# A change to a kernel

A Trainium2 kernel in raw Bass. Each change is traced through the code before it is run; then its result is given, and at the end why.

## The inputs

From the reference program:

~~~python
kernel_name = 'mk_seq_postln_d2_jaxref_r8_0f54eb'
~~~

The reference program's inputs, by name, type and shape:

~~~text
L0_attn_x: float32 [1, 2048, 128]
L0_attn_W_dkv: float32 [128, 32]
L0_attn_W_uk: float32 [32, 512]
L0_attn_W_uv: float32 [32, 512]
L0_attn_W_dq: float32 [128, 64]
L0_attn_W_uq: float32 [64, 512]
L0_attn_W_qr: float32 [64, 256]
L0_attn_W_kr: float32 [128, 32]
L0_attn_W_out: float32 [512, 128]
L0_attn_idx_wq: float32 [128, 256]
L0_attn_idx_wk: float32 [128, 64]
L0_attn_idx_w: float32 [4]
L0_attn_raw_delta: float32 [16]
L0_ffn_w_router: float32 [128, 32]
L0_ffn_w_gate: float32 [32, 128, 128]
L0_ffn_w_up: float32 [32, 128, 128]
L0_ffn_w_down: float32 [32, 128, 128]
L1_attn_gate_W: float32 [1152, 128]
L1_attn_value_W: float32 [128, 128]
L1_attn_gamma: float32 [128]
L1_attn_beta: float32 [128]
L1_ffn_Wg: float32 [8, 128]
L1_ffn_W1: float32 [8, 128, 88]
L1_ffn_W3: float32 [8, 128, 88]
L1_ffn_W2: float32 [8, 88, 128]
L1_ffn_Ws1: float32 [128, 176]
L1_ffn_Ws3: float32 [128, 176]
L1_ffn_Ws2: float32 [176, 128]
~~~

## The kernel

This version passes the check below. Parts that the changes do not touch are left out, as marked.

~~~python
from contextlib import ExitStack
import numpy as np
import concourse.bass as bass
from concourse import mybir
F32 = mybir.dt.float32
BF16 = mybir.dt.bfloat16
F16 = mybir.dt.float16
U32 = mybir.dt.uint32
ALU = mybir.AluOpType
ACT = mybir.ActivationFunctionType
P = 128
L = 2048
D = 128
NT = L // P
CKV, CQ = 32, 64
NH, DH, DR = 8, 64, 32
HALF = DR // 2
NIH = 4
KTS, LW = 96, 64
# ... lines 20 to 22 left out
QB = 16
NB = P // QB
GPB = 4
NG = NB * GPB
WIN = QB + LW
NS = P + WIN
PAD = LW
BIG = 1.0e30
LOW = -3.0e38
E0, C0 = 32, 80
# ... lines 33 to 35 left out
NXB = 4
NEW = 5
ONE_HOT = (1, 2, 3, 4)
KTM = max(ONE_HOT, default=0) + 1
KW = 3 * DR
# ... lines 41 to 47 stand in the diff
FIXED = LW // QB
WARM_TILE, WARM_K, WARM_P, WARM_T = 10, 2, 1, 0
# ... lines 50 to 57 left out
WR = 32
CH = 512
# ... lines 60 to 67 left out
def ring_order(n):
    return sum(1 for m in range(n) if m // NB not in ONE_HOT)
def gathered(o):
    return 64 * (o // RING + (1 if o % RING >= FIXED else 0))
def hot_order(n):
    return sum(1 for m in range(n) if m // NB in ONE_HOT)
# ... lines 74 to 76 left out
def hot_tiles(n):
    return sum(key_tiles(m) for m in range(n) if m // NB in ONE_HOT)
def chunk_base(t):
    return sum(chunks_of(u) for u in range(t))
N0, N1 = -2 * NB, NT * NB + 2 * NB + 3
STAGES = {"add": (1, 0, 1), "norm_scale": (2, 0, 1), "normalize": (3, 0, 1), "x1_t": (5, 1, 2), "x1_copy": (6, 1, 2),
          "router": (7, 1, 2), "route": (8, 1, 2), "gate_exp": (9, 1, 2), "cumulate": (9, 1, 2), "count": (10, 1, 2),
          "place": (10, 0, 2)}
WARM_TAIL = {1: 3, 2: 3, 3: 3, 4: 3, 5: 3, 6: 3, 8: 2, 9: 2, 10: 1, 12: 1, 14: 2, 15: 1}
def stage_step(stage, t):
    step, last_but_one, last = STAGES[stage]
    return NB * (t + 2) + step - (last if t == NT - 1 else last_but_one if t == NT - 2 else 0)
TILE_AT = {stage: {stage_step(stage, t): t for t in range(NT)} for stage in STAGES}
# ... lines 90 to 146 left out
C_ID = 0
# ... lines 148 to 155 left out
C_ONES = C_RS + HALF
# ... lines 157 to 193 left out
def program(nc, dram, out):
    with ExitStack() as ctx:
        def sb(name, shape, dt=F32):
            return ctx.enter_context(nc.sbuf_tensor(name, shape, dt))
        def sem(name):
            return ctx.enter_context(nc.semaphore(name))
# ... lines 200 to 207 left out
        ident = cst[:, C_ID:C_ID + P]
        ones = cst[:, C_ONES:C_ONES + P]
# ... lines 210 to 226 left out
        w_q = sb("w_q", [CQ, 2 * NH * DR])
        w_vo = sb("w_vo", [2 * CKV, NH // 2, D])
        w_i = sb("w_i", [P, NIH])
        w_router = sb("w_router", [P, E0])
        kiT = sb("kiT", [P, L])
        qiT = sb("qiT", [P, 2, L])
        cq_region = sb("cq_region", [P, L])
        cqT = cq_region[0:CQ, :]
        klocT = sb("klocT", [P, PAD + L])
# ... lines 236 to 255 left out
        Q = sb("Q", [P, 2, P, NH])
        KT = sb("KT", [P, 2, GPB, P])
        S = sb("S", [P, 2, NS])
# ... lines 259 to 261 left out
        ot_region = sb("ot_region", [P, 2 * NB * QB * NH])
# ... lines 263 to 270 left out
        x1 = sb("x1", [P, 4, D])
        x1T = sb("x1T", [P, P])
# ... lines 273 to 277 left out
        onehot = sb("onehot", [P, E0])
        ohsum = sb("ohsum", [P, E0])
        rjunk = sb("rjunk", [P, E0])
        gm = sb("gm", [P, NT])
        slot_in = sb("slot_in", [P, NT], U32)
# ... lines 283 to 289 stand in the diff
        key_part = [v.bitcast(BF16).rearrange("p (t n) -> p t n", t=KTM) for v in
                    (kmu_flat[:, 0:parts], kmu_flat[:, parts:2 * parts], zrow[:, 0:parts])]
        rank_t = zrow[:, parts:parts + NSEL]
        key_rest = zrow[:, parts + NSEL:parts + NSEL + KTM * (DR + CKV)].rearrange("p (t n) -> p t n", t=KTM)
# ... lines 294 to 312 left out
        psK = ctx.enter_context(nc.psum_tensor("psK", [P, CH], F32))
        psX = ctx.enter_context(nc.psum_tensor("psX", [P, CH], F32))
        psS = [ctx.enter_context(nc.psum_tensor(f"psS{i}", [P, CH], F32)) for i in range(2)]
        psP = ctx.enter_context(nc.psum_tensor("psP", [P, CH], F32))
        psI = [ctx.enter_context(nc.psum_tensor(f"psI{i}", [P, CH], F32)) for i in range(2)]
        psM = ctx.enter_context(nc.psum_tensor("psM", [P, CH], F32))
        PX = psX[:, 0:P]
# ... lines 320 to 335 stand in the diff
                             dram[w][EG * k:EG * (k + 1)].rearrange("e h f -> h e f")).then_inc(s_we[k % NEW], 16)
        def rotary_angles(eng, link, tmp, tables):
# ... lines 338 to 354 left out
        ring_block = [n for n in range(NT * NB) if n // NB not in ONE_HOT]
        hot_block = [n for n in range(NT * NB) if n // NB in ONE_HOT]
# ... lines 357 to 386 left out
        with nc.Block() as block:
            @block.sync
            def _(sp):
# ... lines 390 to 426 left out
                def load_indices(t, b):
# ... lines 428 to 430 left out
                        sp.wait_ge(s["oh"], hot_tiles(n - 1 if b >= 1 else NB * ONE_HOT[m // NB - 1] + NB - 1))
                    else:
                        sp.wait_ge(s["lrot"], 2)
                    sp.wait_ge(s["ix_w"], 64 * (m // NB + 1))
                    row = idx_rows[m // NB, QB * b:QB * (b + 1), :].rearrange("q r -> (q r)")
                    sp.dma_start(idx_all[m % 2], row.partition_broadcast(P)).then_inc(s_ib[m % 2], 16)
                for t in range(NT):
                    if t in ONE_HOT:
# ... lines 439 to 445 stand in the diff
                        src = bass.AP(val_rows_h, 4 * QB * CKV, [[CKV, WIN], [QB * CKV, NB - 4], [1, CKV]])
                        sp.dma_start(V[:, 0, 4:, :], src).then_inc(s["v_ld"], 16)
                    else:
                        src = bass.AP(val_rows_h, P * t * CKV, [[CKV, WIN], [QB * CKV, NB], [1, CKV]])
                        sp.wait_ge(s["v_ld"], 16 * (4 + t))
# ... lines 451 to 454 left out
                    if t + 1 in ONE_HOT:
                        o = ONE_HOT.index(t + 1)
                        sp.wait_ge(s["idx_ready"], t + 2)
# ... lines 458 to 478 stand in the diff
            @block.gpsimd
            def _(pool):
                pool.memset(zrow[:, :], 0.0).then_inc(s["zeroed"], 1)
                pool.memset(ohsum[:, :], 0.0).then_inc(s["zeroed"], 1)
# ... lines 483 to 495 left out
                for t in range(NT):
                    if t not in ONE_HOT:
                        pool.wait_ge(s["idx_ready"], t + 1)
                        for g in range(FIXED * GPB if t == 0 else 0, NG):
                            o = ring_order(NB * t + g // GPB)
                            if g % GPB == 0 and o == ring_clear:
                                pool.wait_ge(s["lT"], NT)
                                pool.wait_ge(s["val_out"], 32)
                                pool.wait_ge(s["kb"], 7)
                            if g % GPB == 0 and o == RING_G:
                                pool.wait_ge(s["kproj"], 4 * CHUNKS)
                                pool.wait_ge(s["kv_mm"], 2)
# ... lines 508 to 514 stand in the diff
                                ring[o % RING][:, g % GPB, DR:], None, key_rows,
                                bass.IndirectOffsetOnAxis(ap=idx[:, t, g:g + 1], axis=0),
                            ).then_inc(s_g[o % RING], 16)
# ... lines 518 to 525 left out
            def _(pe):
                warm_w = cst[:, C_TRI:C_TRI + P // 2].bitcast(BF16)
                warm_x = cst[:, C_TRI:C_TRI + P].bitcast(BF16)[:, None, :].to_broadcast([P, 2, 2 * P])
                def keep_warm(ps, count):
                    for _ in range(count):
                        pe.matmul(ps[:, :].rearrange("p (a n) -> p a n", a=2), warm_w, warm_x, start=True, stop=True,
                                  skip_group_check=True)
                def index_pair(t, u):
                    c, pair = u // 2, u % 2
                    w = min(CH, keys_of(t) - CH * c)
                    m = 2 * chunk_base(t) + u
                    if m == 0:
                        pe.wait_ge(s["kproj_cp"], 4)
                    else:
# ... lines 540 to 547 stand in the diff
                    for i, (lhs, rows) in enumerate(((w_idxk[:, :], P), (w_idxq[:, 0:P], P), (w_idxq[:, P:2 * P], P),
                                                     (w_dq[:, :], CQ))):
# ... lines 550 to 556 left out
                for h in range(2):
                    for i in range(8):
                        t = 8 * h + i
                        mm = pe.matmul([psS[0], psM][h][:, 64 * i:64 * i + 64], xT[:, P * t:P * (t + 1)], w_kv[:, :],
                                       start=True, stop=True, skip_group_check=True)
# ... lines 562 to 568 stand in the diff
                pe.wait_ge(s["ld_late"], 16 * 7)
                for h in range(NH):
                    mm = pe.matmul(psP[0:CQ, CKV * h:CKV * (h + 1)], w_uqT[:, h, :], w_ukT[:, h, :],
                                   start=True, stop=True, skip_group_check=True)
                mm.then_inc(s["w_mm"], 1)
                for j in range(2):
                    pe.wait_ge(s["w_cp"], 1 + j)
                    for h in range(4):
                        at = CKV * (h % 2)
                        mm = pe.matmul(psP[at:at + CKV, D * (h // 2):D * (h // 2 + 1)], w_uvT[:, 4 * j + h, :],
                                       w_out[:, 4 * j + h, :], start=True, stop=True, skip_group_check=True)
                    mm.then_inc(s["w_mm"], 1)
                def q_project(t):
                    if t == 0:
                        pe.wait_ge(s["w_cp"], 3)
                        pe.wait_ge(s["kproj_cp"], 4 * CHUNKS)
                        pe.wait_ge(s["lat_row"], 4)
# ... lines 586 to 593 stand in the diff
                        pe.wait_ge(s["qf_a"], 3 * (t + 1))
                    else:
# ... lines 596 to 607 stand in the diff
                        pe.wait_ge(s["lT_cp"], NT // 4)
                    keep_warm(psK, WARM_TILE if b == 2 else WARM_K)
# ... lines 610 to 616 stand in the diff
                    pe.wait_ge(s["kb"], 7)
                    for kt in range(kts):
                        o = hot_tiles(n) + kt
                        pe.wait_ge(s["oh"], o + 1)
                        for part in range(3):
# ... lines 622 to 633 stand in the diff
                                 ident[0:NSEL, 0:NSEL]).then_inc(s["w_mm"], 1)
                def scores(n):
                    t, b = divmod(n, NB)
                    if n >= 2:
                        pe.wait_ge(s["s_min"], n - 1)
                    if n >= 2 and (n - 2) // NB in ONE_HOT:
# ... lines 640 to 648 stand in the diff
                        values_transpose(n)
                    ps = psS[n % 2]
                    qb = Q[:, t % 2, QB * b:QB * (b + 1), :].rearrange("p q h -> p (q h)")
                    for j in range(GPB):
# ... lines 653 to 660 stand in the diff
                    if n >= 2:
                        pe.wait_ge(s["o_cp"], n - 1)
                    if n // NB not in ONE_HOT:
                        keep_warm(psP, WARM_P if n + LAG_T < NT * NB else WARM_T)
# ... lines 665 to 671 stand in the diff
                    pe.wait_ge(s["v_ld"], 16 * (5 + t))
                    if n >= 1:
                        pe.wait_ge(s["o_cp"], n)
                    o = psP[0:CKV, 2 * P:3 * P]
                    pe.matmul(o, V[:, t % 2, b, :], PT[0:WIN, n % 2, P:2 * P], start=True, stop=False,
                              skip_group_check=True)
                    if t in ONE_HOT:
                        pe.wait_ge(s["vs_cp"], hot_order(n) + 1)
                    for j in range(GPB):
                        rows = vs[hot_order(n) % NVS][:, j, :] if t in ONE_HOT \
                            else ring[ring_order(n) % RING][:, j, 2 * DR:]
# ... lines 683 to 689 stand in the diff
                        pe.wait_ge(s["bn"], 3 * t)
# ... lines 691 to 725 stand in the diff
                                pe.wait_ge(s["lrot"], 2)
                                pe.wait_ge(s["lat_row"], 4)
                                pe.wait_ge(s["zeroed"], 5)
                            if i >= 2:
                                pe.wait_ge(s["lT_cp"], i - 1)
# ... lines 731 to 766 stand in the diff
                        if c == 0 and t >= 2:
                            act.wait_ge(s["topk"], TOP_STEPS * (t - 1))
                        act.wait_ge(s["i_relu"], 2 * m + 1)
                        act.activation(SC[:, t % 2, CH * c:CH * c + w], R[:, (m // 2) % 2, 0, 0:w], ACT.Copy,
                                       scale=w_i[:, 0:1]).then_inc(s["i_first"], 1)
# ... lines 772 to 807 left out
                for j in range(2):
                    act.wait_ge(s["w_mm"], 2 + j)
                    act.activation(w_vo[:, 2 * j:2 * j + 2, :].rearrange("p h d -> p (h d)"), psP[0:2 * CKV, 0:2 * D],
                                   ACT.Copy).then_inc(s["w_cp"], 1)
                def q_softplus(t):
                    act.wait_ge(s["q_chain"], 5 * t + 1)
# ... lines 814 to 820 stand in the diff
                    act.wait_ge(s["q_e"], 2 * t + 1)
                    act.activation(qe[:, :, :, :], qe[:, :, :, :], ACT.Ln, bias=1.0).then_inc(s["q_e"], 1)
                def q_copies(t):
                    act.wait_ge(s["q_chain"], 5 * (t + 1))
                    act.activation(QF[:, :, DR:DR + HALF], QF[:, :, HALF:DR], ACT.Copy).then_inc(s["qf_a"], 1)
# ... lines 826 to 834 stand in the diff
                    act.wait_ge(s["s_min"], n + 1)
# ... lines 836 to 842 stand in the diff
                    act.wait_ge(s["orec"], n + 1)
                    pr = PR[:, n % 4, 0:NS]
                    act.activation(pr, pr, ACT.Copy, scale=rinv[:, n % 2:n % 2 + 1]).then_inc(s["p_nrm"], 1)
# ... lines 846 to 862 stand in the diff
                                   ).then_inc(s["vs_cp"], 1)
                def rank_copy():
                    act.wait_ge(s["w_mm"], 4)
                    act.wait_ge(s["zslots"], 64)
# ... lines 867 to 881 stand in the diff
                    copied.then_inc(s["o_cp"], 1)
                def norm_scale(t):
                    act.wait_ge(s["bn"], 3 * t + 3)
                    act.activation(lnv[:, 0, 0:1], mv[:, 0, 1:2], ACT.Ln,
                                   bias=cst[:, C_EPS:C_EPS + 1]).then_inc(s["ln_a"], 1)
                    act.wait_ge(s["ln_a"], 2 * t + 1)
                    act.activation(lnv[:, 1, 0:1], lnv[:, 0, 0:1], ACT.Exp, scale=-0.5).then_inc(s["ln_a"], 1)
# ... lines 889 to 895 stand in the diff
                    act.activation(rex[:, :], rlog[:, :], ACT.Exp, bias=rsm[:, 0:1],
                                   accum_out=rsm[:, 1:2]).then_inc(s["lg_e"], 1)
                for n in range(N0, N1):
                    st, b = divmod(n, NB)
# ... lines 900 to 905 left out
                    if 0 <= n - LAG_T < NT * NB:
                        p_copy(n - LAG_T)
                    if 0 <= n - LAG_W < NT * NB:
                        o_copy(n - LAG_W)
# ... lines 910 to 916 stand in the diff
                        for i in range(NT // 4):
                            act.wait_ge(s["lT"], 4 * i + 4)
                            act.activation(klocT[2 * DR:, PAD + CH * i:PAD + CH * (i + 1)], [psK, psP][i % 2][2 * DR:, :],
# ... lines 920 to 937 left out
            def _(dve):
# ... lines 939 to 954 left out
                    dve.tensor_tensor(dst, dst, cst[:, m:m + P], ALU.add).then_inc(s["im"], 1)
# ... lines 956 to 966 left out
                            dve.tensor_copy(idx_half[ONE_HOT.index(t)], idxf[:, :]).then_inc(s["topk"], 1)
# ... lines 968 to 970 left out
                        dve.sem_inc(s["idx_ready"], 1)
# ... lines 972 to 1025 left out
                for i, (a, b, op) in enumerate(((m1, m2, ALU.subtract), (m2, m1, ALU.add))):
                    link(dve.tensor_tensor(rtmp[:, 0, :, :], a, ck, ALU.mult))
                    link(dve.tensor_tensor(rtmp[:, 1, :, :], b, sk, ALU.mult))
                    dve.tensor_tensor(lrow[:, :, 3 * DR + HALF * i:3 * DR + HALF * (i + 1)], rtmp[:, 0, :, :],
# ... lines 1030 to 1036 stand in the diff
                                      30.0, None, ALU.min).then_inc(s["q_chain"], 1)
                def q_products(t):
                    dve.wait_ge(s["q_e"], 2 * t + 2)
                    dve.wait_ge(s["qf_a"], 3 * t + 1)
# ... lines 1041 to 1045 left out
                    dve.tensor_tensor(qt[:, :, :, :], mu.to_broadcast([P, 4, NH * 2, HALF]),
                                      rot[:, 0:4, t, None, :].to_broadcast([P, 4, NH * 2, HALF]),
                                      ALU.mult).then_inc(s["q_chain"], 1)
# ... lines 1049 to 1055 stand in the diff
                    dve.tensor_tensor(to[:, :, :, 0:HALF], tc[:, :, :, 0, :], ts[:, :, :, 1, :],
                                      ALU.subtract).then_inc(s["q_chain"], 1)
                    dve.tensor_tensor(to[:, :, :, HALF:DR], ts[:, :, :, 0, :], tc[:, :, :, 1, :],
                                      ALU.add).then_inc(s["q_chain"], 1)
# ... lines 1060 to 1071 left out
                    dve.tensor_tensor(slot[:, :, 0:2 * DR].rearrange("p j (a f) -> p j a f", a=2), mu,
                                      rank.to_broadcast([P, GPB, 2, DR]), ALU.mult).then_inc(s["g_rot"], 1)
# ... lines 1074 to 1090 stand in the diff
                                      ALU.mult).then_inc(s["k_ev"], 1)
                def split_keys():
# ... lines 1093 to 1097 left out
                    dve.tensor_copy(hi, src).then_inc(s["kb"], 1)
                    dve.wait_ge(s["kb"], 2)
                    dve.tensor_tensor(key_rest, src, hi, ALU.subtract).then_inc(s["kb"], 1)
                    dve.wait_ge(s["kb"], 3)
                    dve.tensor_copy(mid, key_rest).then_inc(s["kb"], 1)
                    dve.wait_ge(s["kb"], 4)
                    dve.tensor_tensor(key_rest, key_rest, mid, ALU.subtract).then_inc(s["kb"], 1)
                    dve.wait_ge(s["kb"], 5)
                    dve.tensor_copy(lo, key_rest).then_inc(s["kb"], 1)
                    dve.wait_ge(s["kb"], 6)
                    for v in key_part:
                        ins = dve.tensor_copy(v[:, :, 0:DR], v[:, :, DR:2 * DR])
# ... lines 1110 to 1116 stand in the diff
                    dve.tensor_tensor_reduce(out=S[:, n % 2, :], in0=psS[n % 2][:, 0:NS], in1=cst[:, m:m + NS],
                                             scale=1.0, scalar=3.0e38, op0=ALU.add, op1=ALU.min,
                                             accum_out=nmin[:, n % 2:n % 2 + 1]).then_inc(s["s_min"], 1)
                def row_inverse(n):
                    dve.wait_ge(s["p_exp"], n + 1)
                    if n >= 2:
# ... lines 1123 to 1129 stand in the diff
                    dve.bn_stats(out=stats[:, 0, :], in_=xa[:, :]).then_inc(s["bn"], 1)
                    dve.wait_ge(s["bn"], 3 * t + 2)
                    dve.bn_aggr(out=mv[:, 0, :], in_=stats[:, 0, :]).then_inc(s["bn"], 1)
                def normalize(t):
                    dve.wait_ge(s["ln_a"], 2 * t + 2)
                    if t >= 4:
                        dve.wait_ge(s["x1d"], t - 3)
                        dve.wait_ge(s["x1_cp"], t - 3)
# ... lines 1138 to 1144 stand in the diff
                    dve.wait_ge(s["lg_cp"], t + 1)
                    dve.max(out=r8[:, :], in_=rlog[:, :]).then_inc(s["rt_a"], 1)
                    dve.wait_ge(s["rt_a"], 4 * t + 1)
                    dve.tensor_scalar(rsm[:, 0:1], r8[:, 0:1], -1.0, None, ALU.mult).then_inc(s["rt"], 1)
                    dve.max_index(out=r8i[:, :], in_max=r8[:, :], in_values=rlog[:, :]).then_inc(s["rt"], 1)
                    dve.wait_ge(s["rt"], 5 * t + 2)
                    dve.tensor_copy(rsm[:, 2:3], r8i[:, 0:1]).then_inc(s["rt"], 1)
                    dve.wait_ge(s["rt"], 5 * t + 3)
# ... lines 1153 to 1159 stand in the diff
                                             accum_out=rsm[:, 3:4]).then_inc(s["rte"], 1)
                def place(t):
                    dve.wait_ge(s["rte"], t + 1)
                    dve.wait_ge(s["lg_e"], t + 1)
                    dve.tensor_scalar(rsm[:, 4:5], rsm[:, 3:4], float(C0), None, ALU.is_le).then_inc(s["rt_a"], 1)
# ... lines 1165 to 1168 left out
                    dve.tensor_tensor(gm[:, t:t + 1], rsm[:, 5:6], rsm[:, 4:5], ALU.mult).then_inc(s["plc"], 1)
# ... lines 1170 to 1176 left out
                for n in range(N0, N1):
                    st, b = divmod(n, NB)
# ... lines 1179 to 1215 left out
def second_part(nc, dram, out, ctx, sem, m, k):
    cst, ident, xr, gm, w_ex, s_we = k["cst"], k["ident"], k["xr"], k["gm"], k["w_ex"], k["s_we"]
# ... lines 1218 to 1220 left out
    bank = k["banks"]
# ... lines 1222 to 1241 left out
    def sb(name, shape, dt=F32):
        return ctx.enter_context(nc.sbuf_tensor(name, shape, dt))
# ... lines 1244 to 1253 left out
    oh = sb("oh", [P, 2, TPC, E1])
# ... lines 1255 to 1354 left out
    def second_tensor(pe):
        warm_w = cst[:, C_TRI:C_TRI + P // 2].bitcast(BF16)
        warm_x = cst[:, C_TRI:C_TRI + P].bitcast(BF16)[:, None, :].to_broadcast([P, 2, 2 * P])
        def keep_warm(ps, count):
            for _ in range(count):
                pe.matmul(ps[:, :].rearrange("p (a n) -> p a n", a=2), warm_w, warm_x, start=True, stop=True,
                          skip_group_check=True)
        expert_gate, expert_linear = (bank[2], bank[6]), (bank[3], bank[7])
        def expert_transpose(g):
# ... lines 1364 to 1366 left out
            for e in range(EG):
                mm = pe.transpose(bank[g % 2][:, C0 * e:C0 * (e + 1)], xb[0:C0, g % NXB, e, :],
                                  ident[0:C0, 0:C0])
            mm.then_inc(s["xbt"], 1)
        def expert_up(g):
# ... lines 1372 to 1375 left out
            for e in range(EG):
                mm = pe.matmul(expert_gate[g % 2][:, C0 * e:C0 * (e + 1)], w_ex[g % NEW][:, 0, e, :],
# ... lines 1378 to 1381 left out
            for e in range(EG):
                mm = pe.matmul(expert_linear[g % 2][:, C0 * e:C0 * (e + 1)], w_ex[g % NEW][:, 1, e, :],
                               xbT[:, g % 2, C0 * e:C0 * (e + 1)], start=True, stop=True, skip_group_check=True)
            mm.then_inc(s["up"], 1)
        def expert_down(g):
# ... lines 1387 to 1389 left out
            for e in range(EG):
                mm = pe.matmul(bank[4 + g % 2][0:C0, D * e:D * (e + 1)], hid[:, g % 2, C0 * e:C0 * (e + 1)],
# ... lines 1392 to 1402 left out
        def x2_transpose(c):
# ... lines 1404 to 1406 left out
            for i, t in enumerate(batch(c)):
                mm = pe.transpose(turned[c][:, P * i:P * (i + 1)], x2[:, t, :], ident)
# ... lines 1409 to 1434 left out
        def mixed_transpose(c):
# ... lines 1436 to 1439 left out
            for t in range(TPC):
                mm = pe.transpose(bank[0][:, P * t:P * (t + 1)], acc[:, P * t:P * (t + 1)], ident)
            mm.then_inc(s["o_t"], 1)
        def x3_transpose(c):
# ... lines 1444 to 1446 left out
            for t in range(TPC):
                mm = pe.transpose(bank[0][:, P * t:P * (t + 1)], x3[:, c % 2, t, :], ident)
# ... lines 1449 to 1722 left out
            dve.tensor_reduce(lmax[:, :], l4, mybir.AxisListType.X, ALU.max).then_inc(s["rt"], 1)
# ... lines 1724 to 1729 left out
            dve.tensor_reduce(lsum[:, :], lg[:, :, :], mybir.AxisListType.X, ALU.add).then_inc(s["rt"], 1)
# ... lines 1731 to 1744 left out
            dve.tensor_copy(t8f[:, :, :], t8i[:, :, :]).then_inc(s["rt"], 1)
        def route_weights(c):
            b = 14 * c
            dve.tensor_tensor(den[:, 0, :], t8[:, :, 0], t8[:, :, 1], ALU.add).then_inc(s["rt"], 1)
            dve.wait_ge(s["rt"], b + 9)
            dve.tensor_scalar(den[:, 0, :], den[:, 0, :], SUM_EPS, None, ALU.add).then_inc(s["rt"], 1)
# ... lines 1751 to 1927 left out
~~~

## The check

Each version is built for the chip and then run in the instruction-level simulator with its race detector on. The run must end, and the outputs must be finite and agree with the reference within bounds. A version can fail by a data race, a semaphore race, a deadlock, NaN or inf, wrong values, a read of memory that it has not written, or a refusal by the build. The simulator fills memory that was never written with NaN and refuses most reads of bytes that still belong to an earlier tile.

## Change 1, to the kernel above

~~~diff
--- before.py
+++ after.py
@@ -41,7 +41,7 @@
 GW = GPB * KW
 RING_G, RING_X, RING_W = 21, 3, 4
 RING = RING_G + RING_X + RING_W
-NVS, NOH = 7, 6
+NVS, NOH = 7, 10
 LAG_S, LAG_M, LAG_E, LAG_R, LAG_N, LAG_T, LAG_W = 1, 2, 3, 4, 5, 6, 7
 LAG_SCATTER = 6
 SPACE = 64
@@ -283,7 +283,8 @@
         slot_out = sb("slot_out", [P, NT], U32)
         zrow = sb("zrow", [P, 5 * P])
         one_hot = [tab[:, :, :, :].rearrange("p a t f -> p (a t f)")[:, CH // 2 * i:CH // 2 * (i + 1)].bitcast(BF16)
-                   for i in range(NOH)]
+                   for i in range(6)]
+        one_hot += [ot_region[:, NH * P + CH // 2 * i:NH * P + CH // 2 * (i + 1)].bitcast(BF16) for i in range(NOH - 6)]
         idx_all = [rtmp[:, i, :, :].rearrange("p t f -> p (t f)").bitcast(F16) for i in range(2)]
         parts = KTM * KW // 2
         kmu_flat = kmu[:, :, :].rearrange("p t f -> p (t f)")
@@ -320,16 +321,32 @@
         PY = psS[1][:, 3 * P:4 * P]
         names = """ld_cst ld_tab ld_x ld_x2 ld_w ld_raw ld_late zeroed zslots kv_mm
             w_mm w_cp kproj kproj_cp rope_p lat_row key_l mu lrot kr_out val_out g_rot lT lT_cp rope rope_a
-            i_mm i_relu i_first comb im topk idx_ready q_mm q_e q_chain qf_a q_t q_cp
-            k_t k_ev s_mm s_min p_exp p_t p_cp pv orec p_nrm o_cp v_ld
-            y_mm bn ln_a x1_n x1d x1_t x1_cp lg_mm lg_e rt_a rt cum_mm lg_cp rte plc slots_ready ld_l1
-            kb oh oh_mm vs_t vs_cp ix_w""".split()
+            i_mm i_relu i_first comb im topk idx_ready q_e q_chain qf_a q_cp
+            pe_a pe_b k_ev s_min p_exp p_cp orec p_nrm o_cp v_ld
+            bn ln_a x1_n x1d x1_cp lg_e rt_a rt lg_cp rte plc slots_ready ld_l1
+            kb oh vs_cp ix_w""".split()
         s = {n: sem("s_" + n) for n in names}
         s_we = [sem(f"s_we{i}") for i in range(NEW)]
         s_sct = [sem(f"s_sct{i}") for i in range(4)]
         s_g = [sem(f"s_g{i}") for i in range(RING)]
         s_ib = [sem(f"s_ib{i}") for i in range(2)]
         index_pairs, index_steps = index_plan()
+        def q_project_step(t):
+            return NB * (t - 1) if t >= 1 else -NB - 1
+        def q_transpose_step(t, j):
+            return NB * (t - 1) + 4 + 2 * j
+        Q_AT = {q_project_step(t): t for t in range(NT)}
+        QT_AT = {q_transpose_step(t, j): (t, j) for t in range(NT) for j in range(2)}
+        LAST_Y = NB * (NT + 1) - 1
+        Y_AT = {NB * (t + 2) - 1: t for t in range(NT - 1)}
+        def tail_of(n):
+            return (n in index_pairs or n in Q_AT or n in QT_AT or n == LAST_Y
+                    or any(n in TILE_AT[stage] for stage in ("x1_t", "router", "cumulate")))
+        a_steps = [n for n in range(N0, N1 + 1) if tail_of(n - 1) or LAG_T <= n < NT * NB + LAG_W]
+        def first_half(n):
+            return sum(1 for m in a_steps if m <= n)
+        def second_half(n):
+            return min(max(n + 1, 0), NT * NB + LAG_S)
         def load_experts(sp, k):
             for i, w in enumerate(("w_gate", "w_up", "w_down")):
                 sp.dma_start(w_ex[k % NEW][:, i, :, :],
@@ -439,7 +456,7 @@
                         for b in range(2):
                             load_indices(t, b)
                     if t >= 2:
-                        sp.wait_ge(s["pv"], NB * (t - 1))
+                        sp.wait_ge(s["pe_a"], first_half(NB * (t - 1) - 1 + LAG_W))
                     if t == 0:
                         for b in range(4):
                             sp.dma_start(V[:, 0, b, :], val_rows[PAD:PAD + WIN, :]).then_inc(s["v_ld"], 16)
@@ -458,21 +475,21 @@
                         to = idx_rows[o].rearrange("(g a) r -> a g r", a=GPB)
                         for a in range(GPB):
                             sp.dma_start(to[a], idx_half[o][32 * a:32 * a + 32, :]).then_inc(s["ix_w"], 16)
-                sp.wait_ge(s["oh_mm"], hot_tiles(NT * NB))
+                sp.wait_ge(s["pe_b"], second_half(hot_block[-1]))
                 sp.wait_ge(s["i_relu"], 4 * chunk_base(NT))
                 sp.wait_ge(s["comb"], 3 * chunk_base(NT))
                 sp.dma_start(w_value, dram["value_W"]).then_inc(s["ld_l1"], 16)
                 sp.dma_start(w_gates, dram["gate_W"]).then_inc(s["ld_l1"], 16)
                 for k in range(NEW):
                     load_experts(sp, k)
-                sp.wait_ge(s["q_mm"], NT)
+                sp.wait_ge(s["pe_a"], first_half(q_project_step(NT - 1) + 1))
                 sp.dma_start(w_down, dram["W_hid2"]).then_inc(s["ld_l1"], 16)
                 sp.dma_start(gamma, dram["gamma"]).then_inc(s["ld_l1"], 16)
                 sp.dma_start(beta, dram["beta"]).then_inc(s["ld_l1"], 16)
                 sp.dma_start(w_g8, dram["Wg"]).then_inc(s["ld_l1"], 16)
                 sp.dma_start(spread_f, dram["spread"]).then_inc(s["ld_l1"], 16)
                 sp.dma_start(ident_f, dram["ident16"]).then_inc(s["ld_l1"], 16)
-                sp.wait_ge(s["pv"], NB * NT)
+                sp.wait_ge(s["pe_a"], first_half(NB * NT - 1 + LAG_W))
                 sp.dma_start(w_up[:, 0, :], dram["W_hid1"]).then_inc(s["ld_l1"], 16)
                 sp.dma_start(w_up[:, 1, :], dram["W_hid3"]).then_inc(s["ld_l1"], 16)
                 second_sync(sp)
@@ -508,7 +525,7 @@
                             if g % GPB == 0 and o == RING - RING_W:
                                 pool.wait_ge(s["w_cp"], 3)
                             if g % GPB == 0 and o >= RING:
-                                pool.wait_ge(s["pv"], ring_block[o - RING] + 1)
+                                pool.wait_ge(s["pe_a"], first_half(ring_block[o - RING] + LAG_W))
                             if g % GPB:
                                 link(pool.memset(spacer[:, :], 0.0))
                             pool.indirect_dma_start(
@@ -540,8 +557,9 @@
                         pe.wait_ge(s["i_relu"], 2 * m)
                     for i in range(2):
                         lhs = qiT[64 * i:64 * i + 64, pair, P * t:P * (t + 1)]
-                        pe.matmul(psI[i][:, 0:w], lhs, kiT[64 * i:64 * i + 64, CH * c:CH * c + w],
-                                  start=True, stop=True).then_inc(s["i_mm"], 1)
+                        mm = pe.matmul(psI[i][:, 0:w], lhs, kiT[64 * i:64 * i + 64, CH * c:CH * c + w],
+                                       start=True, stop=True)
+                    return mm
                 pe.wait_ge(s["ld_w"], 16 * 7)
                 pe.wait_ge(s["ld_x"], 16)
                 def project(c):
@@ -562,7 +580,7 @@
                     mm.then_inc(s["kv_mm"], 1)
                 for t in range(2):
                     for u in range(2):
-                        index_pair(t, u)
+                        index_pair(t, u).then_inc(s["i_mm"], 1)
                 for c in range(1, CHUNKS):
                     project(c)
                 pe.wait_ge(s["kproj_cp"], 4 * CHUNKS)
@@ -586,8 +604,7 @@
                         pe.wait_ge(s["mu"], 4)
                     if t >= 1:
                         pe.wait_ge(s["q_cp"], 2 * t)
-                    pe.matmul(psM[:, :], cqT[:, P * t:P * (t + 1)], w_q[:, :], start=True,
-                              stop=True).then_inc(s["q_mm"], 1)
+                    return pe.matmul(psM[:, :], cqT[:, P * t:P * (t + 1)], w_q[:, :], start=True, stop=True)
                 def q_transpose(t, j):
                     if j == 0:
                         pe.wait_ge(s["q_chain"], 5 * (t + 1))
@@ -596,12 +613,11 @@
                         pe.wait_ge(s["q_cp"], 2 * t + 1)
                     for h in range(4):
                         mm = pe.transpose(psM[:, P * h:P * (h + 1)], QF[:, 4 * j + h, :], ident)
-                    mm.then_inc(s["q_t"], 1)
+                    return mm
                 def front(n):
                     t, b = divmod(n, NB)
                     if t in ONE_HOT:
-                        front_one_hot(n)
-                        return
+                        return front_one_hot(n)
                     if n >= 1:
                         pe.wait_ge(s["k_ev"], n)
                     else:
@@ -610,7 +626,7 @@
                     pe.wait_ge(s["g_rot"], ring_order(n) + 1)
                     for j in range(GPB):
                         mm = pe.transpose(psK[0:KW, P * j:P * (j + 1)], ring[ring_order(n) % RING][:, j, :], ident)
-                    mm.then_inc(s["k_t"], 1)
+                    return mm
                 def front_one_hot(n):
                     kts = key_tiles(n)
                     pe.wait_ge(s["k_ev"], n)
@@ -622,12 +638,11 @@
                             mm = pe.matmul(psK[0:KW, :], key_part[part][:, kt, :], one_hot[o % NOH],
                                            start=(kt == 0 and part == 0), stop=(kt == kts - 1 and part == 2),
                                            skip_group_check=True)
-                        mm.then_inc(s["oh_mm"], 1)
+                    return mm
                 def values_transpose(n):
                     for j in range(GPB):
-                        mm = pe.transpose(psS[n % 2][:, 2 * P + CKV * j:2 * P + CKV * (j + 1)], KT[2 * DR:3 * DR, n % 2, j, :],
-                                          ident[2 * DR:3 * DR, 2 * DR:3 * DR])
-                    mm.then_inc(s["vs_t"], 1)
+                        pe.transpose(psS[n % 2][:, 2 * P + CKV * j:2 * P + CKV * (j + 1)], KT[2 * DR:3 * DR, n % 2, j, :],
+                                     ident[2 * DR:3 * DR, 2 * DR:3 * DR])
                 def rank_transpose():
                     pe.wait_ge(s["rope"], 12)
                     pe.transpose(PX[0:2 * DR, 0:NSEL], rank_tab[0:NSEL, :, :, :].rearrange("p a k f -> p (a k f)"),
@@ -640,9 +655,6 @@
                         pe.wait_ge(s["vs_cp"], hot_order(n - 2) + 1)
                     if b == 1 and t >= 2:
                         pe.wait_ge(s["bn"], 3 * (t - 2) + 1)
-                    if b == NB - 1 and t >= 1:
-                        out_project(t - 1)
-                        pe.wait_ge(s["y_mm"], t)
                     pe.wait_ge(s["k_ev"], n + 1)
                     pe.wait_ge(s["q_cp"], 2 * t + 2)
                     if t in ONE_HOT:
@@ -653,8 +665,8 @@
                         pe.matmul(ps[32 * j:32 * j + 32, 0:P], qb[0:KW, 32 * j:32 * j + 32], KT[0:KW, n % 2, j, :],
                                   start=True, stop=True, skip_group_check=True)
                     w0 = PAD if t == 0 and b < 4 else P * t + QB * b
-                    pe.matmul(ps[:, P:NS], qb[2 * DR:, :], klocT[2 * DR:, w0:w0 + WIN],
-                              start=True, stop=True, skip_group_check=True).then_inc(s["s_mm"], 1)
+                    return pe.matmul(ps[:, P:NS], qb[2 * DR:, :], klocT[2 * DR:, w0:w0 + WIN],
+                                     start=True, stop=True, skip_group_check=True)
                 def p_transpose(n):
                     if n >= 1:
                         pe.wait_ge(s["p_cp"], n)
@@ -665,7 +677,7 @@
                     pe.wait_ge(s["p_nrm"], n + 1)
                     for i in range(2):
                         mm = pe.transpose(psP[:, P * i:P * (i + 1)], PR[:, n % 4, P * i:P * (i + 1)], ident)
-                    mm.then_inc(s["p_t"], 1)
+                    return mm
                 def weighted(n):
                     t, b = divmod(n, NB)
                     pe.wait_ge(s["p_cp"], n + 1)
@@ -683,7 +695,7 @@
                         mm = pe.matmul(o[:, 32 * j:32 * j + 32], rows,
                                        PT[:, n % 2, 32 * j:32 * j + 32], start=False, stop=(j == GPB - 1),
                                        skip_group_check=True)
-                    mm.then_inc(s["pv"], 1)
+                    return mm
                 def out_project(t):
                     pe.wait_ge(s["o_cp"], NB * (t + 1))
                     if t == NT - 1:
@@ -691,35 +703,61 @@
                     for h in range(NH // 2):
                         mm = pe.matmul(PY, OT[:, t % 2, h, :, :].rearrange("p b q -> p (b q)"), w_vo[:, h, :],
                                        start=(h == 0), stop=(h == NH // 2 - 1), skip_group_check=True)
-                    mm.then_inc(s["y_mm"], 1)
+                    return mm
                 def x1_transpose(t):
                     if t >= 1:
                         pe.wait_ge(s["rte"], t)
                     pe.wait_ge(s["x1_n"], t + 1)
-                    pe.transpose(PX, x1[:, t % 4, :], ident).then_inc(s["x1_t"], 1)
+                    return pe.transpose(PX, x1[:, t % 4, :], ident)
                 def router(t):
                     pe.wait_ge(s["x1_cp"], t + 1)
-                    pe.matmul(PX[:, 0:E0], x1T[:, :], w_router[:, :], start=True, stop=True,
-                              skip_group_check=True).then_inc(s["lg_mm"], 1)
+                    return pe.matmul(PX[:, 0:E0], x1T[:, :], w_router[:, :], start=True, stop=True,
+                                     skip_group_check=True)
                 def cumulate(t):
                     pe.wait_ge(s["rt"], 5 * t + 4)
                     pe.matmul(PX[:, E0:2 * E0], cst[:, C_TRI:C_TRI + P], onehot[:, :], start=True, stop=False,
                               skip_group_check=True)
-                    pe.matmul(PX[:, E0:2 * E0], ones, ohsum[:, :], start=False, stop=True,
-                              skip_group_check=True).then_inc(s["cum_mm"], 1)
-                for n in range(N0, N1):
-                    st, b = divmod(n, NB)
-                    keep_warm(psK, WARM_TAIL.get(n - NT * NB, 0))
+                    return pe.matmul(PX[:, E0:2 * E0], ones, ohsum[:, :], start=False, stop=True,
+                                     skip_group_check=True)
+                def tail(n):
+                    mm = None
+                    for t, u in index_pairs.get(n, ()):
+                        mm = index_pair(t, u)
+                    if n in QT_AT:
+                        mm = q_transpose(*QT_AT[n])
+                    if n in Q_AT:
+                        mm = q_project(Q_AT[n])
+                    if n == LAST_Y:
+                        mm = out_project(NT - 1)
+                    if n in TILE_AT["x1_t"]:
+                        mm = x1_transpose(TILE_AT["x1_t"][n])
+                    if n in TILE_AT["router"]:
+                        mm = router(TILE_AT["router"][n])
+                    if n in TILE_AT["cumulate"]:
+                        mm = cumulate(TILE_AT["cumulate"][n])
+                    return mm
+                for n in range(N0, N1 + 1):
+                    mm = tail(n - 1)
+                    if n < N1:
+                        keep_warm(psK, WARM_TAIL.get(n - NT * NB, 0))
                     if 0 <= n - LAG_T < NT * NB:
-                        p_transpose(n - LAG_T)
+                        mm = p_transpose(n - LAG_T)
                     if 0 <= n - LAG_W < NT * NB:
-                        weighted(n - LAG_W)
+                        mm = weighted(n - LAG_W)
+                    if n in a_steps:
+                        mm.then_inc(s["pe_a"], 1)
                     if n == 1:
                         rank_transpose()
+                    mm = None
                     if 0 <= n < NT * NB:
-                        front(n)
+                        mm = front(n)
                     if 0 <= n - LAG_S < NT * NB:
-                        scores(n - LAG_S)
+                        mm = scores(n - LAG_S)
+                    if n in Y_AT:
+                        pe.wait_ge(s["s_min"], n - 1)
+                        mm = out_project(Y_AT[n])
+                    if mm is not None:
+                        mm.then_inc(s["pe_b"], 1)
                     if n == -NB:
                         for i in range(NT // 4):
                             if i == 0:
@@ -731,36 +769,20 @@
                             for j in range(4):
                                 pe.transpose([psK, psP][i % 2][:, P * j:P * (j + 1)], lrow[:, 4 * i + j, :],
                                              ident).then_inc(s["lT"], 1)
-                    for t, u in index_pairs.get(n, ()):
-                        index_pair(t, u)
-                    if 0 <= st + 1 < NT:
-                        if b == 4:
-                            q_transpose(st + 1, 0)
-                        if b == 6:
-                            q_transpose(st + 1, 1)
-                        if b == 0 and st + 1 >= 1:
-                            q_project(st + 1)
-                    if n == -NB - 1:
-                        q_project(0)
-                    if n == NB * (NT + 1) - 1:
-                        out_project(NT - 1)
-                    if n in TILE_AT["x1_t"]:
-                        x1_transpose(TILE_AT["x1_t"][n])
-                    if n in TILE_AT["router"]:
-                        router(TILE_AT["router"][n])
-                    if n in TILE_AT["cumulate"]:
-                        cumulate(TILE_AT["cumulate"][n])
                 second_tensor(pe)
             @block.scalar
             def _(act):
-                def relu_pair(t, u):
+                def relu_pair(t, u, n=None):
                     c, pair = u // 2, u % 2
                     w = min(CH, keys_of(t) - CH * c)
                     m = 2 * chunk_base(t) + u
                     if m // 2 >= 2:
                         act.wait_ge(s["comb"], 3 * (m // 2 - 1))
+                    if n is None:
+                        act.wait_ge(s["i_mm"], m + 1)
+                    else:
+                        act.wait_ge(s["pe_a"], first_half(n + 1))
                     for i in range(2):
-                        act.wait_ge(s["i_mm"], 2 * m + i + 1)
                         act.activation(R[:, (m // 2) % 2, 2 * pair + i, 0:w], psI[i][:, 0:w],
                                        ACT.Relu).then_inc(s["i_relu"], 1)
                     if pair == 0:
@@ -814,7 +836,7 @@
                     if t == 0:
                         act.wait_ge(s["rope_p"], 12)
                     if t >= 1:
-                        act.wait_ge(s["q_t"], 2 * t)
+                        act.wait_ge(s["pe_a"], first_half(q_transpose_step(t - 1, 1) + 1))
                     act.activation(QF[:, :, 2 * DR:3 * DR], psM[:, 0:NH * CKV].rearrange("p (h d) -> p h d", h=NH),
                                    ACT.Copy, scale=-SCALE).then_inc(s["qf_a"], 1)
                     act.activation(qe[:, :, :, :], qe[:, :, :, :], ACT.Exp).then_inc(s["q_e"], 1)
@@ -826,9 +848,9 @@
                     act.activation(QF[:, :, DR + HALF:2 * DR], QF[:, :, 0:HALF], ACT.Copy,
                                    scale=-1.0).then_inc(s["qf_a"], 1)
                 def q_evac(t, j):
-                    act.wait_ge(s["q_t"], 2 * t + j + 1)
+                    act.wait_ge(s["pe_a"], first_half(q_transpose_step(t, j) + 1))
                     if t >= 2 and j == 0:
-                        act.wait_ge(s["s_mm"], NB * (t - 1))
+                        act.wait_ge(s["pe_b"], second_half(NB * (t - 1) - 1 + LAG_S))
                     act.activation(Q[:, t % 2, :, 4 * j:4 * j + 4].rearrange("p q h -> p h q"),
                                    psM[:, :].rearrange("p (h q) -> p h q", h=4), ACT.Copy).then_inc(s["q_cp"], 1)
                 def exps(n):
@@ -836,7 +858,7 @@
                     if n == 0:
                         act.wait_ge(s["zeroed"], 5)
                     if n >= 4:
-                        act.wait_ge(s["p_t"], n - 3)
+                        act.wait_ge(s["pe_a"], first_half(n - 4 + LAG_T))
                     act.activation(PR[:, n % 4, 0:NS], S[:, n % 2, :], ACT.Exp, bias=nmin[:, n % 2:n % 2 + 1],
                                    scale=-1.0, accum_out=psumr[:, n % 4:n % 4 + 1]).then_inc(s["p_exp"], 1)
                 def p_norm(n):
@@ -846,17 +868,14 @@
                 def k_copy(n):
                     if n // NB in ONE_HOT:
                         return
-                    act.wait_ge(s["k_t"], ring_order(n) + 1)
-                    if n >= 2:
-                        act.wait_ge(s["s_mm"], n - 1)
+                    act.wait_ge(s["pe_b"], second_half(n))
                     act.activation(KT[0:KW, n % 2, :, :].rearrange("p g i -> p (g i)"), psK[0:KW, :],
                                    ACT.Copy).then_inc(s["k_ev"], 1)
                 def values_copy(n):
                     m = hot_order(n)
-                    act.wait_ge(s["vs_t"], m + 1)
                     act.wait_ge(s["s_min"], n + 1)
                     if m >= NVS:
-                        act.wait_ge(s["pv"], hot_block[m - NVS] + 1)
+                        act.wait_ge(s["pe_a"], first_half(hot_block[m - NVS] + LAG_W))
                     else:
                         act.wait_ge(s["kproj"], 4 * CHUNKS)
                     act.activation(vs[m % NVS].rearrange("p j n -> p (j n)"), psS[n % 2][:, 2 * P:3 * P], ACT.Copy
@@ -867,15 +886,13 @@
                     act.wait_ge(s["val_out"], 32)
                     act.activation(rank_t[0:2 * DR, :], PX[0:2 * DR, 0:NSEL], ACT.Copy).then_inc(s["w_cp"], 1)
                 def p_copy(n):
-                    act.wait_ge(s["p_t"], n + 1)
-                    if n >= 1:
-                        act.wait_ge(s["pv"], n)
+                    act.wait_ge(s["pe_a"], first_half(n + LAG_T))
                     act.activation(PT[:, n % 2, :], psP[:, 0:2 * P], ACT.Copy).then_inc(s["p_cp"], 1)
                 def o_copy(n):
                     t, b = divmod(n, NB)
-                    act.wait_ge(s["pv"], n + 1)
+                    act.wait_ge(s["pe_a"], first_half(n + LAG_W))
                     if b == 0 and t >= 2:
-                        act.wait_ge(s["y_mm"], t - 1)
+                        act.wait_ge(s["pe_b"], second_half(NB * t - 1))
                     src = psP[0:CKV, 2 * P:3 * P].rearrange("p (q h k) -> p k h q", q=QB, h=NH // 2)
                     for k in range(2):
                         copied = act.activation(OT[CKV * k:CKV * (k + 1), t % 2, :, b, :], src[:, k, :, :], ACT.Copy)
@@ -889,7 +906,7 @@
                 def x1_copy(t):
                     act.wait_ge(s["x1_n"], t + 1)
                     act.activation(xr[:, t, :], x1[:, t % 4, :], ACT.Copy, scale=2.0).then_inc(s["x1d"], 1)
-                    act.wait_ge(s["x1_t"], t + 1)
+                    act.wait_ge(s["pe_a"], first_half(stage_step("x1_t", t) + 1))
                     act.activation(x1T[:, :], PX, ACT.Copy).then_inc(s["x1_cp"], 1)
                 def gate_exp(t):
                     act.wait_ge(s["rt"], 5 * t + 1)
@@ -910,7 +927,7 @@
                     if n == 2:
                         rank_copy()
                     for t, u in index_pairs.get(n - 1, ()):
-                        relu_pair(t, u)
+                        relu_pair(t, u, n - 1)
                     if 0 <= n < NT * NB:
                         k_copy(n)
                     if n == -NB:
@@ -1030,7 +1047,7 @@
                                       rtmp[:, 1, :, :], op).then_inc(s["lrot"], 1)
                     dve.wait_ge(s["lrot"], i + 1)
                 def q_min(t):
-                    dve.wait_ge(s["q_mm"], t + 1)
+                    dve.wait_ge(s["pe_a"], first_half(q_project_step(t) + 1))
                     if t >= 1:
                         dve.wait_ge(s["q_chain"], 5 * t)
                     dve.tensor_scalar(qe[:, :, :, :], psM[:, NH * CKV:].rearrange("p (h k f) -> p h k f", h=NH, k=2),
@@ -1049,7 +1066,7 @@
                 def q_rotate(t):
                     dve.wait_ge(s["q_chain"], 5 * t + 3)
                     if t >= 1:
-                        dve.wait_ge(s["q_t"], 2 * t)
+                        dve.wait_ge(s["pe_a"], first_half(q_transpose_step(t - 1, 1) + 1))
                     parts = qt[:, :, :, :].rearrange("p (a c) (h k) f -> p a c h k f", a=2, k=2)
                     tc, ts = parts[:, :, 0, :, :, :], parts[:, :, 1, :, :, :]
                     to = QF[:, :, :].rearrange("p h (a g) -> p a h g", g=DR)[:, 0:4:3, :, :]
@@ -1074,17 +1091,15 @@
                 def key_match(n):
                     m = hot_order(n)
                     dve.wait_ge(s_ib[m % 2], 16 * (m // 2 + 1))
+                    if m >= 2:
+                        dve.wait_ge(s["pe_b"], second_half(hot_block[m - 2]))
                     for kt in range(key_tiles(n)):
                         o = hot_tiles(n) + kt
-                        if o >= NOH:
-                            dve.wait_ge(s["oh_mm"], o - NOH + 1)
                         dve.tensor_scalar(one_hot[o % NOH], idx_all[m % 2], cst[:, C_KEY + kt:C_KEY + kt + 1], None,
                                           ALU.is_equal).then_inc(s["oh"], 1)
                 def key_rank(n):
-                    dve.wait_ge(s["oh_mm"], hot_tiles(n + 1))
+                    dve.wait_ge(s["pe_b"], second_half(n))
                     dve.wait_ge(s["w_cp"], 4)
-                    if n >= 2:
-                        dve.wait_ge(s["s_mm"], n - 1)
                     to = KT[0:KW, n % 2, :, :].rearrange("p g i -> p (g i)").rearrange("p (q r) -> p q r", r=NSEL)
                     src = psK[0:KW, :].rearrange("p (q r) -> p q r", r=NSEL)
                     dve.tensor_tensor(to, src, rank_t[0:KW, None, :].to_broadcast([KW, QB, NSEL]),
@@ -1110,7 +1125,7 @@
                     ins.then_inc(s["kb"], 1)
                 def s_minimum(n):
                     t, b = divmod(n, NB)
-                    dve.wait_ge(s["s_mm"], n + 1)
+                    dve.wait_ge(s["pe_b"], second_half(n + LAG_S))
                     if n >= 2:
                         dve.wait_ge(s["p_exp"], n - 1)
                     m = C_MASK0 if t == 0 and b < 4 else C_MASK
@@ -1123,7 +1138,10 @@
                         dve.wait_ge(s["p_nrm"], n - 1)
                     dve.reciprocal(rinv[:, n % 2:n % 2 + 1], psumr[:, n % 4:n % 4 + 1]).then_inc(s["orec"], 1)
                 def add_inputs(t):
-                    dve.wait_ge(s["y_mm"], t + 1)
+                    if t < NT - 1:
+                        dve.wait_ge(s["pe_b"], second_half(NB * (t + 2) - 1))
+                    else:
+                        dve.wait_ge(s["pe_a"], first_half(LAST_Y + 1))
                     dve.tensor_tensor(xa[:, :], PY, xr[:, t, :], ALU.add).then_inc(s["bn"], 1)
                 def row_stats(t):
                     dve.wait_ge(s["bn"], 3 * t + 1)
@@ -1138,7 +1156,7 @@
                     dve.tensor_scalar(x1[:, t % 4, :], xa[:, :], mv[:, 0, 0:1], lnv[:, 1, 0:1], ALU.subtract,
                                       ALU.mult).then_inc(s["x1_n"], 1)
                 def route(t):
-                    dve.wait_ge(s["lg_mm"], t + 1)
+                    dve.wait_ge(s["pe_a"], first_half(stage_step("router", t) + 1))
                     if t >= 1:
                         dve.wait_ge(s["lg_e"], t)
                     dve.tensor_copy(rlog[:, :], PX[:, 0:E0]).then_inc(s["lg_cp"], 1)
@@ -1153,7 +1171,7 @@
                     dve.tensor_scalar(onehot[:, :], cst[:, C_IOTA:C_IOTA + E0], rsm[:, 2:3], None,
                                       ALU.is_equal).then_inc(s["rt"], 1)
                 def count(t):
-                    dve.wait_ge(s["cum_mm"], t + 1)
+                    dve.wait_ge(s["pe_a"], first_half(stage_step("cumulate", t) + 1))
                     dve.tensor_tensor(ohsum[:, :], ohsum[:, :], onehot[:, :], ALU.add).then_inc(s["rt"], 1)
                     dve.tensor_tensor_reduce(out=rjunk[:, :], in0=PX[:, E0:2 * E0], in1=onehot[:, :], scale=1.0,
                                              scalar=0.0, op0=ALU.mult, op1=ALU.add,
~~~

### Trace

1. The diff, in order.
- `NOH` 6 to 10. `one_hot` slots 6..9 move into `ot_region[:, 1024:2048]`.
- Many per-product PE semaphores are replaced by `pe_a` and `pe_b`, with helpers `first_half`, `second_half`, `tail_of`, `Y_AT`.
- Sync and pool waits on `pv`, `oh_mm`, `q_mm` are rewritten.
- PE functions return `mm`. `tail(n-1)` runs at the start of step n. `out_project(t)` leaves `scores` for step `8(t+2)-1`, writing `PY` in bank psS[1].
- ACT waits change in relu, q, exps, k_copy, values_copy, p_copy, o_copy, x1_copy.
- DVE waits change in q_min, q_rotate, key_match, key_rank, s_minimum, add_inputs, route, count.

2. Shapes of the new one-hot slots. `NB = 8`, so `ot_region` has 2*8*16*8 = 2048 fp32 columns. Slot i = 3 ends at 1024 + 256*4 = 2048, so it is in bounds. `OT` is used as 64 partitions by 2*4*8*16 = 1024 columns. Its declaration is left out, so its place, and any other tenant of the upper half, is not settled on the printed lines.

3. Does `pe_b` count as its helper says? `front` covers n = 0..127, `scores(n-1)` covers n = 1..128, and `Y_AT` holds steps 15, 23, ..., 127. Each step 0..128 therefore increments once, 129 in all. `second_half(n)` gives n+1 capped at 129. It agrees.

4. Does `pe_a` agree? `p_transpose` covers steps 6..133 and `weighted` 7..134, which is the range `LAG_T <= n < 135`. Outside it, `tail_of(n-1)` names the same tables as `tail`. `LAST_Y = 135` is served at step 136, inside `N1 + 1`. The Trainium skill's TensorE page says MATMULs complete in program order, so one increment on the last of a half covers the earlier ones. The counts close.

5. One-hot reuse. `key_match` now waits `second_half(hot_block[m-2])` once per block. If a block has at most `KTM = 5` tiles, blocks m-1 and m hold at most 10, so tile o-10 belongs to block m-2 or earlier, and its matmuls have completed. The body of `key_tiles` is left out; `KTM` sizes the parts it indexes. The slot count matches.

6. KT reuse and `k_copy`. It waits for step n's second half, which contains `scores(n-1)` and hence the older readers of `KT[n % 2]`. `scores(n-1)` needs `k_ev >= n`, which `k_copy(n-1)` or `key_rank(n-1)` gives. No cycle shows there. A further need is `vs_cp` for block n-3, whose ACT place is in left-out lines.

7. The psP bank. `p_copy(n-6)` and `o_copy(n-7)` both wait `first_half(n)`, after `weighted(n-7)`. The next `p_transpose(n-5)` waits `p_cp >= n-5` and `o_cp >= n-6`. PE writes and ACT reads of psP never meet. `weighted(n-7)` needs `p_cp >= n-6`, given by the previous ACT step, so no cycle either.

8. `OT` and `o_copy`. For b = 0, t = 2 it waits `second_half(15)` = 16, the step of `out_project(0)`, the last reader of `OT[:, 0]`. In the other direction, `out_project(0)` at step 15 waits `o_cp >= 8`, and `o_copy(7)` runs at ACT step 14. Closed.

9. Now the moved `out_project` and the bank of `PY = psS[1][:, 3P:4P]`. Removed, from inside `scores(8t+15)`:
`out_project(t - 1)`, which stood below
`pe.wait_ge(s["vs_cp"], hot_order(n - 2) + 1)`.
Added, at step n in `Y_AT`: `pe.wait_ge(s["s_min"], n - 1)` and then `mm = out_project(Y_AT[n])`.
First trip, t = 0, n = 15. The wait is `s_min >= 14`, so `s_minimum(13)` has finished its DVE read of psS[1]. Is block 13's other reader finished too?

10. Block 13 is in tile 1, which is in `ONE_HOT`. `values_transpose(13)` writes `psS[1][:, 256:384]`, and ACT's `values_copy(13)` reads those columns after `act.wait_ge(s["s_min"], n + 1)`, that is `s_min >= 14`. This is the very event that releases `out_project(0)`, which writes columns 384..511 of the same bank. The old place waited `vs_cp >= hot_order(13) + 1 = 6` first, so the copy had ended.

11. Could another wait at PE step 15 imply `vs_cp >= 6`? `scores(14)` waits `vs_cp >= hot_order(12) + 1 = 5`, which is `values_copy(12)` only. `front(15)` waits `k_ev >= 15`, given by `key_rank(14)` on DVE. `out_project` waits `o_cp >= 8`, from ACT step 14. `p_transpose(9)` waits `p_nrm >= 10` and `p_cp >= 9`; `weighted(8)` waits `vs_cp >= 1`. None names copy 13. In ACT's order, `values_copy(13)` needs `scores(13)` from PE step 14 and then `s_minimum(13)`, so it falls about step 15 or later, behind the ACT work that PE has awaited. Its call line is left out, but no printed wait orders the two.

12. The bytes are disjoint, but the Trainium skill's PSUM page says that a TensorE write and a ScalarE read in the same bank and quadrant collide even at disjoint columns. Both span all 128 partitions. The same happens for t = 1 (step 23, block 21), t = 2 (step 31, block 29) and t = 3 (step 39, block 37). A middle cold trip, t = 8 at step 79, has no `values_copy` and is clean.

13. `add_inputs(0)` waits `second_half(15)` = 16, the step that holds `out_project(0)`; the later `scores(17)` still waits on `bn`. The last tile uses `first_half(136)`. These carry the right values.

14. Weighing. Counts, reuse and most bank hand-offs close. What remains is the `vs_cp` guard lost when `out_project` moved: a PE write and an ACT read of psS[1], released by the same `s_min` value, in four tiles. The forecast is a data race of the bank-conflict kind, first at step 15. The doubt is whether disjoint columns are reported, and the left-out ACT order.

Verdict before the run: it fails with a data race (chance of passing: 27 in 100).

### Result

The version failed with a data race.

~~~text
PsumBankConflict: PSUM bank conflict (core 0): Activation READ(psS1) and the earlier PE WRITE(psS1) both use PSUM bank 3, partitions 0-31, and nothing orders them: the earlier instruction is PE instruction #406 and engine Activation is only synchronized with PE instructions through #387.
Prior Instruction I-2935 :  PE Matmult out=[dt.float32@psS1_set+384:[[512, 128], [1, 128]]] in=[dt.float32@w_vo_set+384:[[512, 64], [1, 128]], dt.float32@ot_region_set+384:[[2048, 64], [1, 128]]] start_tensor_calc=False stop_tensor_calc=True tile_size=(64, 128) tile_position=(0, 0)  update:S[s_pe_b]++1
Current Instruction I-8601 : ACT Activation wait:S[s_kproj]>=16 out=[dt.float32@xT_set+1792:[[2048, 128], [1, 128]]] in=[dt.float32@psS1_set+256:[[512, 128], [1, 128]], 0, 1, 0] func=ActivationFunctionType.Copy  update:S[s_vs_cp]++1
~~~

## Trying a fix

Step 10 found it: PE #406 is `out_project(0)` at step 15, incrementing `s_pe_b`; the Activation read at `psS1_set+256` is `values_copy(13)`. The repair here makes PE await that copy through `vs_cp`, at the shared `Y_AT` site, covering all four tiles of step 12.

~~~diff
--- before.py
+++ after.py
@@ -755,4 +755,6 @@
                         mm = scores(n - LAG_S)
                     if n in Y_AT:
+                        if (n - 2) // NB in ONE_HOT:
+                            pe.wait_ge(s["vs_cp"], hot_order(n - 2) + 1)
                         pe.wait_ge(s["s_min"], n - 1)
                         mm = out_project(Y_AT[n])
~~~

At steps 15, 23, 31 and 39 the wait asks for 6, 14, 22 and 30 copies, so the ACT read of psS1 ends before PE writes it. The risk is a cycle: ACT must reach the copy without needing that step's `pe_b`. `k_copy(n)` returns early there, and the reported lack of ordering shows copy 13 precedes any wait covering #406. Left-out call order and other tenants of `ot_region` keep some doubt. Chance of passing: 85 in 100.

The patched version passed the check.

The run confirms the forecast: the build and the check pass, with no cycle and no second fault shown; it was not run on a chip. The patch cures the fault: ACT's copy now ends before the PE write. It gives up their overlap in four steps, and that step's `pe_b` count also waits for the copy. Calling `out_project` below the old guard in `scores` would order them too, but undo the move.

## Why change 1 failed

The rule is in the Trainium skill's PSUM page: two engines that access one bank and quadrant at the same time collide even at disjoint columns. Before the change the `vs_cp` guard above `out_project` in `scores` protected these lines; `s_min` covers only the DVE reader. The page's measurements show errors and wrong reads, so a run on a chip would be at risk of both when the two overlap; not run there.

The trace in hindsight. The forecast was right. The deciding steps 9, 10 and 12 hold: the lost `vs_cp >= 6` guard, and the bank rule at disjoint columns. Recounted: 129 `pe_b` increments, `hot_order(13) + 1` = 6, steps 15, 23, 31 and 39 against blocks 13, 21, 29 and 37.

The end of step 11, "it falls about step 15 or later", rested on left-out ACT lines; the message confirms that ACT was not ordered with that write. The patched version's pass shows that ACT reaches the copy without needing that step's `pe_b`. Step 14's doubt about disjoint columns is settled: both column ranges were reported. Step 2's open point on where `OT` lies is partly settled: the message shows it in `ot_region` on 64 partitions, and the patched version keeps the new slots. No second fault was named.

To carry over. When a PE write is moved out of a function, list every wait above its old place and check which other-engine reader of the same PSUM bank each one held off, disjoint columns included. A wait on one reader of the bank (`s_min`) does not cover another reader that the same event releases.
